# A change to a kernel

A Trainium2 kernel in raw Bass. Each change is traced through the code before it is run; then its result is given, and at the end why.

## The inputs

The reference program's inputs, by name, type and shape:

~~~text
x: float32 [8, 256, 128]
ctx_1024: float32 [8, 256, 128]
L0_xattn_Wq: float32 [128, 128]
L0_xattn_bq: float32 [128]
L0_xattn_Wk: float32 [128, 128]
L0_xattn_bk: float32 [128]
L0_xattn_Wv: float32 [128, 128]
L0_xattn_bv: float32 [128]
L0_xattn_Wo: float32 [128, 128]
L0_xattn_bo: float32 [128]
L0_ffn_gate_w: float32 [15, 128]
L0_ffn_fc1_w: float32 [15, 256, 128]
L0_ffn_fc1_b: float32 [15, 256]
L0_ffn_geglu_mult: float32 [15, 128]
L0_ffn_fc2_w: float32 [15, 128, 128]
L0_ffn_fc2_b: float32 [15, 128]
L0_ffn_s_fc1_w: float32 [512, 128]
L0_ffn_s_fc1_b: float32 [512]
L0_ffn_s_geglu_mult: float32 [256]
L0_ffn_s_fc2_w: float32 [128, 256]
L0_ffn_s_fc2_b: float32 [128]
~~~

## The kernel

This version passes the check below. Parts that the changes do not touch are left out, as marked.

~~~python
from contextlib import ExitStack
import numpy as np
import concourse.bass as bass
from concourse import mybir
F32 = mybir.dt.float32
BF16 = mybir.dt.bfloat16
I32 = mybir.dt.int32
U32 = mybir.dt.uint32
ACT = mybir.ActivationFunctionType
ALU = mybir.AluOpType
AX = mybir.AxisListType
P = 128
BATCHES, SEQ, D = 8, 256, 128
HEADS = 16
HD = D // HEADS
QT = SEQ // P
TILES = BATCHES * QT
E, TOPK, F, FS = 15, 3, 128, 256
SHARED = FS // F
EA = E + SHARED
SCALE = float(HD) ** -0.5
# ... lines 22 to 27 left out
T = BATCHES * SEQ
ROW = D + 2
REGION = T + P
UNIT = REGION // P
UNROLL = 4
SLOT_TILES = -(-(T * TOPK // P + E - 1) // UNROLL) * UNROLL
# ... lines 34 to 40 stand in the diff
K_ROWS = [(0, 0, 1), (1, 0, 1), (2, 0, 1), (3, 1, 1), (4, 1, 1), (5, 2, 1)]
QX_ROWS = [(0, 0, 2), (2, 0, 1)]
KX_ROWS = [(0, 0, 1), (1, 0, 1), (2, 1, 1)]
M_ROW = 6 * HD
S_SLOTS = [(0, 2), (2, 4), (4, 6), (6, 8), (8, 10), (10, 11), (11, 12)] + [(12, 12)] * 5
class Batch:
    def __init__(self, c, turn=None):
        self.c, self.turn = c, turn
    def __add__(self, n):
        return Batch(self.c + n, self.turn)
    @property
    def real(self):
        return 0 <= self.c < BATCHES
    @property
    def par(self):
        return self.c % 2
    def val(self, per, k):
        v = per * self.c + k
        return v if self.turn is None else self.turn * (2 * per) + v
    def half(self, per, k):
        v = per * (self.c // 2) + k
        return v if self.turn is None else self.turn * per + v
    def tile(self, width):
        v = self.c * width
        return v if self.turn is None else self.turn * (2 * width) + v
def steps(eng, step):
    for c in range(-3, 1):
        step(Batch(c))
    with eng.Fori(0, 2) as turn:
        step(Batch(1, turn))
# ... lines 71 to 76 stand in the diff
    with ExitStack() as ctx:
        def sb(name, shape, dt=F32):
            return ctx.enter_context(nc.sbuf_tensor(name, shape, dt))
        def ps(name):
            return ctx.enter_context(nc.psum_tensor(name, [P, BANK], F32))
        def sem(name):
# ... lines 83 to 85 left out
        o_bank = [ps("o_bank0"), ps("o_bank1")]
        m_bank = [ps("m_bank0"), ps("m_bank1")]
        parts_dram = nc.dram_tensor("parts_dram", [2, 2, 3, P, SEQ], BF16).ap()
        slots_dram = nc.dram_tensor("slots_dram", [(E + 1) * REGION, ROW], F32).ap()
        y_dram = nc.dram_tensor("y_dram", [TOPK * T, D], F32).ap()
        ident = sb("ident", [P, P])
# ... lines 92 to 106 left out
        w1 = sb("w1", [D, EA, 2 * F])
        b1 = sb("b1", [F, EA, 2])
        w2 = sb("w2", [F, EA, D])
        mult = sb("mult", [F, EA])
        b1_row = sb("b1_row", [P, E + 1, 2 * F])
        b2_row = sb("b2_row", [P, E + 1, D])
        before = sb("before", [P, P], BF16)
# ... lines 114 to 117 left out
        full = sb("full", [P, SEQ // HEADS])
        tile_no = sb("tile_no", [P, SLOT_TILES])
        own = sb("own", [P, 1])
        pad_rows = sb("pad_rows", [P, ROW])
# ... lines 122 to 216 left out
        def within(m, first, n, w):
            flat = m[:].rearrange("p h t -> p (h t)").bitcast(F32)
            return flat[:, first:first + n * w].rearrange("p (n w) -> p n w", w=w)
        lmax = sb("lmax", [P, TILES])
# ... lines 221 to 232 left out
        to_slot = sb("to_slot", [P, TILES, TOPK], I32)
        picked = sb("picked", [P, TILES, TOPK, E])
        weight = sb("weight", [P, TILES, TOPK])
# ... lines 236 to 239 left out
        ends = sb("ends", [E, 1])
        passed = sb("passed", [E, 2, SLOT_TILES], BF16)
        tile_e = sb("tile_e", [P, SLOT_TILES], I32)
        tile_row = sb("tile_row", [P, SLOT_TILES])
        tile_row_i = sb("tile_row_i", [P, SLOT_TILES], I32)
        slot_row = sb("slot_row", [P, SLOT_TILES])
        pad_at = sb("pad_at", [P, 16], I32)
        gelu = within(qy[0], 0, 4, SEQ)
        act_ = within(qy[0], 4 * SEQ, 4, SEQ)
        slots = within(qy[1], 0, UNROLL, ROW)
        hb = within(qy[1], UNROLL * ROW, UNROLL, 2 * F)
        sxT = within(ky[0], 0, UNROLL, P)
        ge = within(ky[0], UNROLL * P, UNROLL, F)
        ae = within(ky[0], 2 * UNROLL * P, UNROLL, F)
# ... lines 254 to 261 stand in the diff
        less_max = sem("less_max")
        exp_gate = sem("exp_gate")
        w2_scaled = sem("w2_scaled")
        iotas = sem("iotas")
        mask_ready = sem("mask_ready")
        ranked = sem("ranked")
# ... lines 268 to 281 left out
        slot_in = [sem(f"slot_in{u}") for u in range(UNROLL)]
        x_turned = sem("x_turned")
        sxT_evac = sem("sxT_evac")
        h_done = sem("h_done")
        hb_ready = sem("hb_ready")
        ge_done = sem("ge_done")
        a_done = sem("a_done")
        aT_done = sem("aT_done")
        aT_evac = sem("aT_evac")
        y_done = sem("y_done")
        home_step = sem("home_step")
        y_ready = sem("y_ready")
        y_taken = sem("y_taken")
        scattered = [sem(f"scattered{u}") for u in range(UNROLL)]
# ... lines 296 to 298 left out
        h_bank = s_bank + t_bank
        y_all = [m[:].rearrange("p h t -> p (h t)").bitcast(F32).rearrange("p (t d) -> p t d", d=D)
                 for m in (qx[0], kx[0], qx[1])]
        def reg_values(src, engine, top, why):
            return nc.values_load_multi_w_load_instructions(src, engines=[engine], min_val=0, max_val=top,
                                                            skip_runtime_bounds_check_because=why)[1]
        def rows(dram, par, which, first, n):
            return dram[par, which, first:first + n].rearrange("r (d h) t -> (r d) (h t)", h=HEADS)
        block = ctx.enter_context(nc.Block())
        @block.sync
        def _(sp):
# ... lines 310 to 325 left out
            def load(dst, which, table, par, done):
                for row, first, n in table:
                    sp.dma_start(dst[row * HD:(row + n) * HD].rearrange("p h t -> p (h t)"),
                                 rows(parts_dram, par, which, first, n)).then_inc(done, 16)
            def step(b):
                if (b + 1).real:
                    c, par = b + 1, (b + 1).par
                    if (b + -1).real:
                        sp.wait_ge(t_done, (b + -1).val(GROUPS, GROUPS))
                    else:
                        sp.wait_ge(y_zeroed, 4)
                    sp.wait_ge(parts_out[par], c.half(48, 48))
                    load(qy[par], 0, Q_ROWS, par, y_load[par])
                    load(ky[par], 1, K_ROWS, par, y_load[par])
                if (b + 3).real:
                    if (b + 1).real:
                        sp.wait_ge(v_done, (b + 1).val(1, 1))
                    sp.dma_start(ctxT[(b + 3).par][:], ins["ctxT"][:, bass.ds((b + 3).tile(SEQ), SEQ)]
                                 ).then_inc(ctx_in[(b + 3).par], 16)
                if (b + 2).real:
                    c, par = b + 2, (b + 2).par
                    sp.wait_ge(hi_ready, c.val(1, 1))
                    store_part(par, 0)
                    sp.wait_ge(mid_ready, c.val(1, 1))
                    store_part(par, 1)
                    sp.wait_ge(parts_out[par], c.half(48, 32))
                    if not b.real:
                        sp.wait_ge(x_zeroed, 4)
                    load(qx[par], 0, QX_ROWS, par, x_load[par])
                    load(kx[par], 1, KX_ROWS, par, x_load[par])
                    sp.wait_ge(lo_ready, c.val(1, 1))
                    store_part(par, 2)
                if b.c == -1:
                    sp.dma_start(w1[:], ins["w1T"]).then_inc(ffn_w_in, 16)
                    sp.dma_start(w2[:], ins["w2T"]).then_inc(ffn_w_in, 16)
                    sp.dma_start(b1[:], ins["b1"]).then_inc(ffn_w_in, 16)
                    sp.dma_start(mult[:], ins["mult"]).then_inc(ffn_w_in, 16)
                    sp.dma_start(b1_row[:].rearrange("p e f -> p (e f)"),
                                 ins["b1_row"].partition_broadcast(P)).then_inc(ffn_w_in, 16)
                    sp.dma_start(b2_row[:].rearrange("p e f -> p (e f)"),
                                 ins["b2_row"].partition_broadcast(P)).then_inc(ffn_w_in, 16)
            steps(sp, step)
            sp.wait_ge(iotas, IOTAS)
            sp.dma_start(slots_dram[E * REGION:E * REGION + P, :], pad_rows[:]).then_inc(padded, 16)
            sp.wait_ge(tables_ready, TABLES)
            at = reg_values(pad_at[0:1, 0:E], mybir.EngineType.SP, E * REGION, "a region has room for its rows")
            for e in range(E):
# ... lines 373 to 387 stand in the diff
                for k in range(TOPK):
                    sp.dma_start(y_all[k][:, c * n:(c + 1) * n, :], y_v[k, :, c * n:(c + 1) * n, :]).then_inc(y_in[c], 16)
            out_v = out.rearrange("b (j p) d -> p (b j) d", p=P)
            for c in range(CHUNKS):
                sp.wait_ge(combined, (c + 1) * n * TOPK)
                sp.dma_start(out_v[:, c * n:(c + 1) * n, :], x1_all[:, c * n:(c + 1) * n, :]).then_inc(out_done, 16)
            sp.wait_ge(out_done, 16 * CHUNKS)
        @block.tensor
        def _(pe):
            mm = nc.tensor.matmul
            def s_group(b, g):
# ... lines 399 to 409 left out
                mm(view[:, :, keys - P:], identb[:], mask_s[:, None, :].to_broadcast([P, len(heads), P]),
                   start=True, stop=True)
                for k, h in enumerate(heads):
                    last = mm(view[:, k, :], qx[b.par][:, h, tile * P:(tile + 1) * P], kx[b.par][:, h, 0:keys],
                              start=False, stop=True, skip_group_check=True)
                last.then_inc(s_done, 1)
            def t_group(b, g):
# ... lines 417 to 431 left out
                mm(view[:, :, 0:P], identb[:], mask_t[:, None, :].to_broadcast([P, len(heads), P]),
# ... lines 433 to 460 left out
            def qk_proj(b):
# ... lines 462 to 466 left out
                mm(m_bank[1][:, SEQ:2 * SEQ], wk[:], ctxT[b.par][:], start=True, stop=True).then_inc(qk_done, 1)
# ... lines 468 to 527 left out
            def step(b):
                for slot in range(GROUPS):
                    if (b + 1).real:
                        for g in range(*S_SLOTS[slot]):
                            s_group(b + 1, g)
                    if b.real:
                        t_group(b, slot)
                    if slot == 0 and (b + 2).real:
                        xn_transposes(b + 2)
                    if slot == 2 and (b + 2).real:
                        qk_proj(b + 2)
                    if slot == 3 and (b + -1).real:
                        o_transposes(b + -1)
                    if slot == 4 and (b + 1).real:
                        v_proj(b + 1)
                    if slot == 6 and (b + -1).real:
                        on_transposes(b + -1)
                    if slot == 8 and (b + -1).real:
                        out_proj(b + -1)
                    if slot == 9 and (b + 1).real:
                        m_transposes(b + 1)
                    if slot == 10 and (b + -1).real:
                        x1n_transposes(b + -1)
                    if slot == 11 and (b + -1).real:
                        gate_logits(b + -1)
                    if slot == 1 and (b + -1).real:
                        av_burst(b + -1, BURSTS - 1)
                    if slot % 2 and slot >= 3 and b.real:
                        av_burst(b, (slot - 3) // 2)
            steps(pe, step)
            def rank(r):
                t0, t1 = ROUNDS[r]
                view = m_bank[0][:, 0:(t1 - t0) * E].rearrange("p (t e) -> p t e", e=E)
                pe.wait_ge(mask_ready, r + 1)
                last = mm(view, before[:], mask_e[:, t0:t1, :], start=True, stop=True)
                for t in range(t1 - 1):
                    lo = max(t + 1, t0)
                    last = mm(view[:, lo - t0:, :], ones[:], mask_e[:, t:t + 1, :].to_broadcast([P, t1 - lo, E]),
# ... lines 566 to 569 left out
            for t in range(TILES):
                mm(m_bank[1][0:E, 0:16], mask_e[:, t, :], ones[:, 0:16], start=(t == 0), stop=(t == TILES - 1))
            for t in range(TILES):
                last = mm(m_bank[1][:, 16:16 + E], ones[:], mask_e[:, t, :], start=False, stop=True,
# ... lines 574 to 576 left out
            mm(o_bank[0][0:E, 0:16], upto[0:E, 0:E], n_tiles_b[:].to_broadcast([E, 16]), start=True, stop=True
               ).then_inc(ends_done, 1)
            pe.wait_ge(passed_ready, 1)
            mm(o_bank[1][:, 0:2 * SLOT_TILES], ones[0:E, :], passed[:].rearrange("p a j -> p (a j)"),
# ... lines 581 to 584 left out
            with pe.Fori(0, BATCHES // 2) as i:
                for k in range(2):
                    xc = x1nT_all[:, bass.ds((2 * i + k) * SEQ, SEQ)]
                    for h in range(SHARED):
                        n = 2 * k + h
                        pe.wait_ge(sh_a, 4 * i + 1)
                        mm(h_bank[n][:, 0:SEQ], w1[:, E + h, 0:F], xc, start=True, stop=True)
                        mm(h_bank[n][:, SEQ:], w1[:, E + h, F:], xc, start=True, stop=True).then_inc(sh_h_done, 1)
                for k in range(2):
                    pe.wait_ge(sh_a, 4 * i + 2 * k + 3)
                    pe.wait_ge(sh_added, 2 * i + k + 1)
                    for t in range(QT):
                        yb = o_bank[k][:, t * P:(t + 1) * P]
                        mm(yb, ones32[:], b2_row[0:1, E, :], start=True, stop=False)
                        for h in range(SHARED):
                            last = mm(yb, act_[:, 2 * k + h, t * P:(t + 1) * P], w2[:, E + h, :],
# ... lines 601 to 634 stand in the diff
            def step(b):
                for slot in range(GROUPS):
                    if b.real:
                        g = slot
                        act.wait_ge(t_done, b.val(GROUPS, g + 1))
                        if g >= 4:
                            act.wait_ge(av_done, b.val(BURSTS, (g - 4) // 2 + 1))
                        elif (b + -1).real:
# ... lines 643 to 645 left out
                    if slot == 0 and (b + 2).real:
# ... lines 647 to 649 left out
                        nc.scalar.activation(xnT[:], m_bank[0][:, 0:SEQ], ACT.Identity).then_inc(xnT_evac, 1)
                    if slot == 2 and (b + 2).real:
# ... lines 652 to 654 left out
                        for k, bias in enumerate((bq, bk)):
                            nc.scalar.activation(qk32[:, k, :], m_bank[1][:, k * SEQ:(k + 1) * SEQ], ACT.Identity,
                                                 bias=bias[:]).then_inc(qk_evac, 1)
                    if slot == 2 and (b + -1).real:
                        act.wait_ge(av_done, (b + -1).val(BURSTS, BURSTS))
                        nc.scalar.activation(o_sb[:], o_bank[(b + -1).par][:], ACT.Identity).then_inc(o_evac, 1)
                    if slot == 6 and (b + -1).real:
                        act.wait_ge(onT_done, (b + -1).val(1, 1))
                        nc.scalar.activation(onT[:], m_bank[0][:, 0:SEQ], ACT.Identity).then_inc(onT_evac, 1)
                    if slot == 9 and (b + 1).real:
# ... lines 665 to 667 left out
                        nc.scalar.activation(mT[:], m_bank[0][:].bitcast(BF16)[0:3 * HEADS, 0:SEQ],
                                             ACT.Identity).then_inc(mT_evac, 1)
# ... lines 670 to 676 left out
                    if slot == 10 and (b + -1).real:
                        act.wait_ge(x1nT_done, (b + -1).val(1, 1))
                        for dst in (x1nT[:], x1nT_all[:, bass.ds((b + -1).tile(SEQ), SEQ)]):
                            nc.scalar.activation(dst, m_bank[1][:, 0:SEQ], ACT.Identity).then_inc(x1nT_evac, 1)
                        nc.scalar.activation(rows_all[:, bass.ds((b + -1).tile(QT), QT), 0:D], x1n[:],
                                             ACT.Identity).then_inc(x1n_saved, 1)
            steps(act, step)
            for r, (t0, t1) in enumerate(ROUNDS):
                act.wait_ge(less_max, r + 1)
                nc.scalar.activation(probs_e[:, t0:t1, 0:E], probs_e[:, t0:t1, 0:E], ACT.Exp).then_inc(exp_gate, 1)
            act.wait_ge(ffn_w_in, 16 * 6)
            with act.Fori(0, BATCHES // 2) as i:
                for n in range(4):
                    act.wait_ge(sh_h_done, 4 * i + n + 1)
# ... lines 691 to 716 stand in the diff
            for i in range(2):
                flat = ky[i][:].rearrange("p h t -> p (h t)").bitcast(F32)
                nc.vector.memset(flat, 0.0).then_inc(ky_zero, 1)
                dve.wait_ge(ky_zero, i + 1)
                nc.vector.memset(flat[32:64], ones_pair).then_inc(y_zeroed, 1)
            nc.vector.memset(probs_e[:], -1.0).then_inc(ky_zero, 1)
# ... lines 723 to 742 left out
            def tiles_of(arr, b):
                return [arr[:, bass.ds(b.tile(QT) + t, 1), :].rearrange("p o d -> p (o d)") for t in range(QT)]
            def step(b):
                for slot in range(GROUPS):
# ... lines 747 to 755 left out
                    if slot == 4 and (b + -1).real:
                        c = b + -1
                        dve.wait_ge(oT_done, c.val(1, 1))
                        view = m_bank[0][:].rearrange("p (g w) -> p g w", w=32)
                        nc.vector.reciprocal(rden[:], view[:, :, 2 * HD:4 * HD:HD]).then_inc(recip_done, 1)
                        dve.wait_ge(recip_done, c.val(1, 1))
                        nc.vector.tensor_tensor(
                            on[:].rearrange("p t (g i d) -> p (t g) i d", i=2, d=HD),
                            view[:, :, 0:2 * HD].rearrange("p g (i d) -> p g i d", d=HD),
                            rden[:, :, :, None].to_broadcast([P, QT * 8, 2, HD]), ALU.mult).then_inc(norm_done, 1)
                    if slot == 5 and (b + 1).real:
# ... lines 767 to 772 left out
                        for i in range(2):
                            nc.vector.tensor_tensor(
# ... lines 775 to 777 left out
                                ALU.add).then_inc(v_evac, 1)
# ... lines 779 to 782 left out
                    if slot == 7 and (b + 3).real:
                        c = b + 3
                        first = (x_in, 16) if c.c == 0 else (x_rest_in, 16)
                        layer_norm_stats(tiles_of(x_all, c), stats1, mv1, ln1_stats, ln1_mv, c, first)
                    if slot == 8 and (b + 3).real:
# ... lines 788 to 791 left out
                        for t, src in enumerate(tiles_of(x_all, c)):
                            nc.vector.tensor_scalar(xn[:, t, :], src, mv1[:, t, 0:1], rstd1[:, t:t + 1],
                                                    ALU.subtract, ALU.mult).then_inc(xn_ready, 1)
                    if slot == 9 and (b + -1).real:
# ... lines 796 to 798 left out
                        nc.vector.tensor_tensor(
                            x1_all[:, bass.ds(c.tile(QT), QT), :], m_bank[1][:, 0:QT * D].rearrange("p (t d) -> p t d", d=D),
                            x_all[:, bass.ds(c.tile(QT), QT), :], ALU.add).then_inc(x1_ready, 1)
                        layer_norm_stats(tiles_of(x1_all, c), stats2, mv2, ln2_stats, ln2_mv, c,
                                         (x1_ready, c.val(1, 1)))
                    if slot == 10 and (b + -1).real:
# ... lines 805 to 808 left out
                        for t, src in enumerate(tiles_of(x1_all, c)):
                            nc.vector.tensor_scalar(x1n[:, t, :], src, mv2[:, t, 0:1], rstd2[:, t:t + 1],
                                                    ALU.subtract, ALU.mult).then_inc(x1n_ready, 1)
# ... lines 812 to 823 left out
            def choose(r):
# ... lines 825 to 832 left out
                nc.vector.tensor_tensor(pe_, lg, wide(lmax), ALU.subtract).then_inc(less_max, 1)
# ... lines 834 to 849 left out
                chained(nc.vector.tensor_reduce(wsum[:, ts], pe_, AX.X, ALU.add))
                chained(nc.vector.tensor_scalar(wsum[:, ts], wsum[:, ts], 1e-20, None, ALU.add))
                chained(nc.vector.reciprocal(winv[:, ts], wsum[:, ts]))
                nc.vector.tensor_tensor(comb[:, ts, :], pe_, wide(winv), ALU.mult)
                dve.wait_ge(ranked, r + 1)
                dve.wait_ge(iotas, IOTAS)
                chained(nc.vector.tensor_tensor(
                    place[:, ts, :], m_bank[0][:, 0:n * E].rearrange("p (t e) -> p t e", e=E),
                    place0[:, None, :].to_broadcast([P, n, E]), ALU.add))
                chained(nc.vector.tensor_tensor(place[:, ts, :], place[:, ts, :], marked[:, ts, 0:E], ALU.mult))
# ... lines 860 to 862 left out
                nc.vector.tensor_scalar(rows_all[:, ts, D + 1:], top_place[:, ts, 1:2], -1.0, None, ALU.add)
                nc.vector.tensor_scalar(to_slot[:, ts, :], top_place[:, ts, 0:TOPK], -1.0, None, ALU.add
                                        ).then_inc(offs_ready, 1)
                chained(nc.vector.tensor_tensor(
                    picked[:, ts], place[:, ts, None, :].to_broadcast([P, n, TOPK, E]),
                    top_place[:, ts, 0:TOPK, None].to_broadcast([P, n, TOPK, E]), ALU.is_equal))
                chained(nc.vector.tensor_tensor(
                    picked[:, ts], picked[:, ts], comb[:, ts, None, :].to_broadcast([P, n, TOPK, E]), ALU.mult))
                nc.vector.tensor_reduce(weight[:, ts, :], picked[:, ts], AX.X, ALU.add)
# ... lines 872 to 874 left out
            chained(nc.vector.tensor_tensor(tile_ge[:], m_bank[1][0:E, 0:16], full[0:E, :], ALU.is_gt))
            chained(nc.vector.tensor_reduce(n_tiles[:], tile_ge[:], AX.X, ALU.add))
            nc.vector.tensor_copy(n_tiles_b[:], n_tiles[:]).then_inc(n_ready, 1)
            nc.vector.tensor_scalar(skip[:], n_tiles[:], -1.0, float(UNIT), ALU.mult, ALU.add)
            nc.vector.scalar_tensor_tensor(out=pad_at[:, 0:E], in0=m_bank[1][:, 16:16 + E], scalar=-1.0, in1=place0[:],
                                           op0=ALU.add, op1=ALU.add).then_inc(tables_ready, 1)
            dve.wait_ge(ends_done, 1)
            chained(nc.vector.tensor_copy(ends[:], o_bank[0][0:E, 0:1]))
            nc.vector.tensor_scalar(passed[:, 0, :], tile_no[0:E, :], ends[:], None, ALU.is_ge)
            nc.vector.tensor_scalar(passed[:, 1, :], tile_no[0:E, :], ends[:], skip[:], ALU.is_ge, ALU.mult
                                    ).then_inc(passed_ready, 1)
            dve.wait_ge(tiles_known, 1)
            nc.vector.tensor_copy(tile_e[:], o_bank[1][:, 0:SLOT_TILES])
            chained(nc.vector.tensor_tensor(tile_row[:], o_bank[1][:, SLOT_TILES:2 * SLOT_TILES], tile_no[:], ALU.add))
            chained(nc.vector.tensor_scalar(tile_row[:], tile_row[:], float(E * UNIT), float(P), ALU.min, ALU.mult))
            nc.vector.tensor_copy(tile_row_i[:], tile_row[:]).then_inc(tables_ready, 1)
            nc.vector.tensor_scalar(slot_row[:], tile_row[:], own[:], None, ALU.add).then_inc(tables_ready, 1)
            dve.wait_ge(ffn_w_in, 16 * 6)
            for e in range(EA):
# ... lines 894 to 902 stand in the diff
                    nc.vector.scalar_tensor_tensor(out=act_[:, n, :], in0=h_bank[n][:, 0:SEQ], scalar=b1[:, E + n % 2, 0:1],
                                                   in1=gelu[:, n, :], op0=ALU.add, op1=ALU.mult).then_inc(sh_a, 1)
                for k in range(2):
                    dve.wait_ge(sh_y_done, 2 * i + k + 1)
# ... lines 907 to 949 stand in the diff
                for k in range(TOPK):
                    for t in range(c * n, (c + 1) * n):
                        if k:
                            dve.wait_ge(combined, c * n * TOPK + (k - 1) * n + t - c * n + 1)
                        nc.vector.scalar_tensor_tensor(out=x1_all[:, t, :], in0=y_all[k][:, t, :],
                                                       scalar=weight[:, t, k:k + 1], in1=x1_all[:, t, :],
                                                       op0=ALU.mult, op1=ALU.add).then_inc(combined, 1)
        @block.gpsimd
        def _(pool):
            g = nc.gpsimd
            for k, m in enumerate((ident, identb)):
                g.memset(m[:], 0.0).then_inc(const_zero, 1)
                pool.wait_ge(const_zero, k + 1)
                g.affine_select(out=m[:], in_=m[:], compare_op=ALU.not_equal, fill=1.0, base=0,
                                pattern=[[-1, P]], channel_multiplier=1).then_inc(consts, 1)
            for k, (m, step_, mult_) in enumerate(((mask_s, -1, 1), (mask_t, 1, -1))):
                g.memset(m[:], 0.0).then_inc(const_zero, 1)
                pool.wait_ge(const_zero, k + 3)
                g.affine_select(out=m[:], in_=m[:], compare_op=ALU.is_ge, fill=MASKED, base=0,
                                pattern=[[step_, P]], channel_multiplier=mult_).then_inc(consts, 1)
# ... lines 970 to 977 left out
            g.memset(ones[:], 1.0).then_inc(iotas, 1)
            g.memset(ones32[:], 1.0).then_inc(iotas, 1)
            for k, (m, first) in enumerate(((before, -1), (upto, 0))):
                g.memset(m[:], 1.0).then_inc(const_zero, 1)
                pool.wait_ge(const_zero, k + 5)
                g.affine_select(out=m[:], in_=m[:], compare_op=ALU.is_ge, fill=0.0, base=first,
                                pattern=[[1, P]], channel_multiplier=-1).then_inc(iotas, 1)
# ... lines 985 to 991 stand in the diff
            pool.wait_ge(const_zero, 8)
            g.memset(pad_rows[:, D:D + 1], NOBODY).then_inc(iotas, 1)
            def rstd(b, mv, ve, out_, s_mv, s_ve, s_out):
                pool.wait_ge(s_mv, b.val(QT, QT))
                g.tensor_tensor(ve[:], mv[:, :, 1], eps[:], ALU.add).then_inc(s_ve, 1)
# ... lines 997 to 1000 left out
            def step(b):
                if b.c == -3:
                    for i in range(2):
                        g.memset(qy[i][:].rearrange("p h t -> p (h t)").bitcast(F32), 0.0).then_inc(y_zeroed, 1)
                        g.memset(vaug[i][:], 0.0).then_inc(v_ones, 1)
                    pool.wait_ge(v_ones, 2)
                    for i in range(2):
                        for k in range(2):
                            v = vaug[i][:].rearrange("p t (g i) w -> p (t g) (i w)", i=2)
                            g.memset(v[:, :, k * 40 + 2 * HD:k * 40 + 2 * HD + 1], 1.0).then_inc(v_ones, 1)
                if (b + 2).real:
                    c = b + 2
                    par = c.par
                    pool.wait_ge(hi_ready, c.val(1, 1))
                    g.tensor_tensor(rest[:], qk32[:], parts[par][:, 0], ALU.subtract).then_inc(rest_ready, 1)
                    pool.wait_ge(mid_ready, c.val(1, 1))
                    g.tensor_tensor(parts[par][:, 2], rest[:], parts[par][:, 1], ALU.subtract).then_inc(lo_ready, 1)
                if (b + 3).real:
                    c = b + 3
                    rstd(c, mv1, ve1, rstd1, ln1_mv, ln1_ve, ln1_rstd)
                if (b + 1).real:
                    c = b + 1
                    pool.wait_ge(s_reduced, c.val(GROUPS, GROUPS))
                    if b.real:
                        pool.wait_ge(mT_done, b.val(1, 1))
                    g.tensor_tensor(cut(0), negm[:], zero32[:], ALU.add).then_inc(mcut, 1)
                    pool.wait_ge(mcut, c.val(3, 1))
                    g.tensor_tensor(mrest[:], negm[:], cut(0), ALU.subtract).then_inc(mcut, 1)
                    pool.wait_ge(mcut, c.val(3, 2))
                    g.tensor_tensor(cut(1), mrest[:], zero32[:], ALU.add).then_inc(mcut, 1)
                    pool.wait_ge(mcut, c.val(3, 3))
                    g.tensor_tensor(cut(2), mrest[:], cut(1), ALU.subtract).then_inc(msplit, 1)
                if (b + 1).real:
                    c = b + 1
                    xs = x_all[:, bass.ds(c.tile(QT), QT), :]
                    pool.wait_ge(xn_ready, c.val(QT, QT))
                    g.tensor_tensor(xs, xs, bo[:], ALU.add).then_inc(xb_ready, 1)
                if (b + -1).real:
                    rstd(b + -1, mv2, ve2, rstd2, ln2_mv, ln2_ve, ln2_rstd)
            pool.wait_ge(attn_w_in, 16 * 11)
            steps(pool, step)
            pool.wait_ge(iotas, IOTAS)
            for r, (t0, t1) in enumerate(ROUNDS):
                pool.wait_ge(offs_ready, r + 1)
                pool.wait_ge(x1n_saved, t1 // QT)
                for t in range(t0, t1):
                    for k in range(TOPK):
# ... lines 1048 to 1061 stand in the diff
_HOST = {
    "x": lambda a: a["x"],
    "ctxT": lambda a: a["ctx_1024"].reshape(BATCHES * SEQ, D).T,
    "WqT": lambda a: by_dim(a["L0_xattn_Wq"]).T,
    "WkT": lambda a: by_dim(a["L0_xattn_Wk"]).T,
    "WvT": lambda a: a["L0_xattn_Wv"].T,
    "WoT": lambda a: a["L0_xattn_Wo"].T,
# ... lines 1069 to 1072 left out
    "gateT": lambda a: a["L0_ffn_gate_w"].T,
    "w1T": lambda a: _stack(a["L0_ffn_fc1_w"].reshape(E, 2, F, D), a["L0_ffn_s_fc1_w"].reshape(2, SHARED, F, D)
                            .transpose(1, 0, 2, 3)).transpose(3, 0, 1, 2).reshape(D, EA, 2 * F),
    "b1": lambda a: _stack(a["L0_ffn_fc1_b"].reshape(E, 2, F), a["L0_ffn_s_fc1_b"].reshape(2, SHARED, F)
                           .transpose(1, 0, 2)).transpose(2, 0, 1),
    "w2T": lambda a: _stack(a["L0_ffn_fc2_w"], a["L0_ffn_s_fc2_w"].reshape(D, SHARED, F).transpose(1, 0, 2))
    .transpose(2, 0, 1),
    "mult": lambda a: _stack(a["L0_ffn_geglu_mult"], a["L0_ffn_s_geglu_mult"].reshape(SHARED, F)).T,
    "b1_row": lambda a: _stack(a["L0_ffn_fc1_b"].reshape(1, -1).T, a["L0_ffn_s_fc1_b"].reshape(-1, 1)[0:2 * F]).T,
    "b2_row": lambda a: _stack(a["L0_ffn_fc2_b"], a["L0_ffn_s_fc2_b"].reshape(1, D)).reshape(1, (E + 1) * D),
# ... lines 1083 to 1085 left out
def _stack(a, b):
    return np.concatenate([a, b], axis=0)
# ... lines 1088 to 1100 left out
~~~

## The check

Each version is built for the chip and then run in the instruction-level simulator with its race detector on. The run must end, and the outputs must be finite and agree with the reference within bounds. A version can fail by a data race, a semaphore race, a deadlock, NaN or inf, wrong values, a read of memory that it has not written, or a refusal by the build. The simulator fills memory that was never written with NaN and refuses most reads of bytes that still belong to an earlier tile.

## Change 1, to the kernel above

~~~diff
--- before.py
+++ after.py
@@ -34,7 +34,7 @@
 BODIES = SLOT_TILES // UNROLL
 CHUNKS = 4
 ROUNDS = [(0, 16)]
-IOTAS = 10
+IOTAS = 9
 TABLES = 3
 NOBODY = 1.0e6
 Q_ROWS = [(0, 0, 3), (3, 0, 2), (5, 0, 1)]
@@ -71,6 +71,24 @@
         step(Batch(2, turn))
     for c in range(5, BATCHES + 1):
         step(Batch(c))
+class Group:
+    def __init__(self, c, turn=None):
+        self.c, self.turn = c, turn
+    def __add__(self, n):
+        return Group(self.c + n, self.turn)
+    @property
+    def real(self):
+        return 0 <= self.c < BODIES
+    def val(self, per, k):
+        v = per * self.c + k
+        return v if self.turn is None else self.turn * per + v
+def group_steps(eng, step, first, full):
+    for c in range(first, full):
+        step(Group(c))
+    with eng.Fori(0, BODIES - 1 - full) as turn:
+        step(Group(full, turn))
+    for c in range(BODIES - 1, BODIES + 1):
+        step(Group(c))
 def head_of(r, i, j):
     return 8 * r + 2 * j + i
 def build(nc, ins, out):
@@ -254,8 +272,7 @@
         aeT = within(ky[0], 3 * UNROLL * P, UNROLL, P)
         ye = within(ky[1], 0, UNROLL, D)
         which_k = sb("which_k", [P, UNROLL])
-        home_f = sb("home_f", [P, UNROLL])
-        nowhere = sb("nowhere", [P, 1], I32)
+        home_f = sb("home_f", [P, SLOT_TILES])
         home = sb("home", [P, UNROLL], I32)
         held = sb("held", [P, SLOT_TILES])
         seq = sem("gate_math")
@@ -373,15 +390,19 @@
                 sp.dma_start(slots_dram[bass.ds(at[e], P), :], pad_rows[:]).then_inc(padded, 16)
             sp.wait_ge(padded, 16 * (E + 1))
             sp.wait_ge(dispatched, 16 * TILES * TOPK)
-            with sp.Fori(0, BODIES) as i:
-                row = reg_values(tile_row_i[0:1, bass.ds(UNROLL * i, UNROLL)], mybir.EngineType.SP, E * REGION,
+            def load_group(g):
+                row = reg_values(tile_row_i[0:1, bass.ds(g.val(UNROLL, 0), UNROLL)], mybir.EngineType.SP, E * REGION,
                                  "the last region's first row is the maximum")
                 for u in range(UNROLL):
-                    sp.wait_ge(x_turned, UNROLL * i + u + 1)
-                    sp.wait_ge(home_step, 3 * i + 3)
+                    if (g + -1).real:
+                        sp.wait_ge(x_turned, (g + -1).val(UNROLL, u + 1))
+                        sp.wait_ge(home_step, (g + -1).val(3, 3))
                     sp.dma_start(slots[:, u, :], slots_dram[bass.ds(row[u], P), :]).then_inc(slot_in[u], 16)
+            load_group(Group(0))
+            with sp.Fori(0, BODIES - 1) as turn:
+                load_group(Group(1, turn))
             for u in range(UNROLL):
-                sp.wait_ge(scattered[u], 16 * (BODIES + 1))
+                sp.wait_ge(scattered[u], 16 * BODIES)
             y_v = y_dram.rearrange("(k t p) d -> k p t d", k=TOPK, p=P)
             n = TILES // CHUNKS
             for c in range(CHUNKS):
@@ -601,34 +622,54 @@
                                       start=False, stop=(h == SHARED - 1))
                     last.then_inc(sh_y_done, 1)
             pe.wait_ge(sh_added, 2 + BATCHES)
-            with pe.Fori(0, BODIES) as i:
-                ex = reg_values(tile_e[0:1, bass.ds(UNROLL * i, UNROLL)], mybir.EngineType.PE, E, "counts at most E ends")
+            def experts_at(g, eng):
+                return reg_values(tile_e[0:1, bass.ds(g.val(UNROLL, 0), UNROLL)], eng, E, "counts at most E ends")
+            def step(g):
+                now, prev, nxt = g, g + -1, g + 1
+                ex = experts_at(now, mybir.EngineType.PE) if now.real else None
+                ex_prev = experts_at(prev, mybir.EngineType.PE) if prev.real else None
                 def turn_x(u):
-                    pe.wait_ge(slot_in[u], 16 * i + 16)
-                    nc.tensor.transpose(m_bank[u // 2][:, (u % 2) * P:(u % 2 + 1) * P], slots[:, u, 0:D], ident[:]).then_inc(x_turned, 1)
+                    if nxt.real:
+                        if now.real and u == 0:
+                            pe.wait_ge(sxT_evac, now.val(2, 2))
+                        pe.wait_ge(slot_in[u], nxt.val(16, 16))
+                        nc.tensor.transpose(m_bank[0][:, u * P:(u + 1) * P], slots[:, u, 0:D], ident[:]
+                                            ).then_inc(x_turned, 1)
                 def fc1(u):
-                    pe.wait_ge(sxT_evac, 2 * i + u // 2 + 1)
-                    mm(h_bank[u][:, 0:2 * F], sxT[:, u, :],
-                       w1[:, bass.ds(ex[u], 1), :].rearrange("p o f -> p (o f)"), start=True, stop=True).then_inc(h_done, 1)
+                    if now.real:
+                        pe.wait_ge(sxT_evac, now.val(2, u // 2 + 1))
+                        if prev.real:
+                            pe.wait_ge(hb_ready, prev.val(UNROLL, u + 1))
+                        mm(h_bank[u][:, 0:2 * F], sxT[:, u, :], w1[:, bass.ds(ex[u], 1), :].rearrange("p o f -> p (o f)"),
+                           start=True, stop=True).then_inc(h_done, 1)
                 def turn_a(u):
-                    pe.wait_ge(a_done, UNROLL * i + u + 1)
-                    nc.tensor.transpose(m_bank[u % 2][:, 0:P], ae[:, u, :], ident[:]).then_inc(aT_done, 1)
+                    if prev.real:
+                        pe.wait_ge(a_done, prev.val(UNROLL, u + 1))
+                        nc.tensor.transpose(m_bank[1][:, (u % 2) * P:(u % 2 + 1) * P], ae[:, u, :], ident[:]
+                                            ).then_inc(aT_done, 1)
                 def fc2(u):
-                    pe.wait_ge(aT_evac, UNROLL * i + u + 1)
-                    pe.wait_ge(y_taken, UNROLL * i + u + 1)
-                    mm(o_bank[u % 2][:, 0:D], aeT[:, u, :],
-                       w2[:, bass.ds(ex[u], 1), :].rearrange("p o f -> p (o f)"), start=True, stop=True).then_inc(y_done, 1)
+                    if prev.real:
+                        pe.wait_ge(aT_evac, prev.val(2, u // 2 + 1))
+                        if (prev + -1).real and u % 2 == 0:
+                            pe.wait_ge(y_taken, (prev + -1).val(UNROLL, u + 2))
+                        mm(o_bank[u // 2][:, (u % 2) * D:(u % 2 + 1) * D], aeT[:, u, :],
+                           w2[:, bass.ds(ex_prev[u], 1), :].rearrange("p o f -> p (o f)"), start=True, stop=True
+                           ).then_inc(y_done, 1)
+                fc1(0)
+                turn_a(0)
+                turn_a(1)
+                fc1(1)
                 for u in range(UNROLL):
                     turn_x(u)
-                fc1(0)
-                fc1(1)
                 fc1(2)
-                turn_a(0)
+                fc2(0)
+                fc2(1)
+                turn_a(2)
+                turn_a(3)
                 fc1(3)
-                fc2(0)
-                for u in range(1, UNROLL):
-                    turn_a(u)
-                    fc2(u)
+                fc2(2)
+                fc2(3)
+            group_steps(pe, step, -1, 2)
         @block.scalar
         def _(act):
             act.wait_ge(attn_w_in, 16 * 11)
@@ -691,26 +732,37 @@
                     act.wait_ge(sh_a, 4 * i + 1)
                     nc.scalar.activation(gelu[:, n, :], h_bank[n][:, SEQ:], ACT.Gelu,
                                          bias=b1[:, E + n % 2, 1:2]).then_inc(sh_gelu, 1)
-            with act.Fori(0, BODIES) as i:
+            def step(g):
+                now, prev, nxt = g, g + -1, g + 1
                 def evac_x(k):
-                    act.wait_ge(x_turned, UNROLL * i + 2 * k + 2 + UNROLL)
-                    nc.scalar.activation(sxT[:, 2 * k:2 * k + 2, :], m_bank[k][:, 0:2 * P].rearrange("p (u q) -> p u q", u=2),
-                                         ACT.Identity).then_inc(sxT_evac, 1)
+                    if nxt.real:
+                        act.wait_ge(x_turned, nxt.val(UNROLL, UNROLL))
+                        if now.real:
+                            act.wait_ge(h_done, now.val(UNROLL, 2 * k + 2))
+                        nc.scalar.activation(sxT[:, 2 * k:2 * k + 2, :],
+                                             m_bank[0][:, 2 * k * P:(2 * k + 2) * P].rearrange("p (u q) -> p u q", u=2),
+                                             ACT.Identity).then_inc(sxT_evac, 1)
                 def gelu_e(u):
-                    act.wait_ge(hb_ready, UNROLL * i + u + 1)
-                    nc.scalar.activation(ge[:, u, :], hb[:, u, F:], ACT.Gelu).then_inc(ge_done, 1)
-                def evac_a(u):
-                    act.wait_ge(aT_done, UNROLL * i + u + 1)
-                    nc.scalar.activation(aeT[:, u, :], m_bank[u % 2][:, 0:P], ACT.Identity).then_inc(aT_evac, 1)
+                    if now.real:
+                        act.wait_ge(hb_ready, now.val(UNROLL, u + 1))
+                        nc.scalar.activation(ge[:, u, :], hb[:, u, F:], ACT.Gelu).then_inc(ge_done, 1)
+                def evac_a(k):
+                    if prev.real:
+                        act.wait_ge(aT_done, prev.val(UNROLL, 2 * k + 2))
+                        if (prev + -1).real:
+                            act.wait_ge(y_done, (prev + -1).val(UNROLL, 2 * k + 2))
+                        nc.scalar.activation(aeT[:, 2 * k:2 * k + 2, :],
+                                             m_bank[1][:, 0:2 * P].rearrange("p (u q) -> p u q", u=2),
+                                             ACT.Identity).then_inc(aT_evac, 1)
+                gelu_e(0)
+                evac_a(0)
+                gelu_e(1)
                 evac_x(0)
+                gelu_e(2)
+                evac_a(1)
+                gelu_e(3)
                 evac_x(1)
-                gelu_e(0)
-                gelu_e(1)
-                gelu_e(2)
-                evac_a(0)
-                gelu_e(3)
-                for u in range(1, UNROLL):
-                    evac_a(u)
+            group_steps(act, step, -1, 2)
         @block.vector
         def _(dve):
             ones_pair = float(np.uint32(0x3F803F80).view(np.float32))
@@ -894,9 +946,6 @@
                 nc.vector.tensor_scalar(w2[:, e, :], w2[:, e, :], mult[:, e:e + 1], None, ALU.mult).then_inc(w2_scaled, 1)
             nc.vector.memset(lmax[:, 0:1], 0.0).then_inc(sh_a, 1)
             nc.vector.memset(lmax[:, 1:2], 0.0).then_inc(sh_added, 2)
-            nc.vector.memset(lmax[:, 2:3], 0.0).then_inc(x_turned, UNROLL)
-            nc.vector.memset(lmax[:, 3:4], 0.0).then_inc(home_step, 3)
-            nc.vector.memset(lmax[:, 8:9], 0.0).then_inc(y_taken, 2)
             with dve.Fori(0, BATCHES // 2) as i:
                 for n in range(4):
                     dve.wait_ge(sh_gelu, 4 * i + n + 1)
@@ -907,43 +956,70 @@
                     tile = x1_all[:, bass.ds((2 * i + k) * QT, QT), :]
                     nc.vector.tensor_tensor(tile, o_bank[k][:, 0:QT * D].rearrange("p (t d) -> p t d", d=D), tile,
                                             ALU.add).then_inc(sh_added, 1)
-            with dve.Fori(0, BODIES) as i:
-                ex = reg_values(tile_e[0:1, bass.ds(UNROLL * i, UNROLL)], mybir.EngineType.DVE, E, "counts at most E ends")
+            def step(g):
+                now, prev, nxt = g, g + -1, g + 1
+                def experts_at(at):
+                    return reg_values(tile_e[0:1, bass.ds(at.val(UNROLL, 0), UNROLL)], mybir.EngineType.DVE, E,
+                                      "counts at most E ends")
+                ex = experts_at(now) if now.real else None
+                ex_prev = experts_at(prev) if prev.real else None
                 def bias1(u):
-                    dve.wait_ge(h_done, UNROLL * i + u + 1)
-                    nc.vector.tensor_tensor(hb[:, u, :], h_bank[u][:, 0:2 * F],
-                                            b1_row[:, bass.ds(ex[u], 1), :].rearrange("p o f -> p (o f)"),
-                                            ALU.add).then_inc(hb_ready, 1)
+                    if now.real:
+                        dve.wait_ge(h_done, now.val(UNROLL, u + 1))
+                        if prev.real and u == 0:
+                            dve.wait_ge(a_done, prev.val(UNROLL, UNROLL))
+                        nc.vector.tensor_tensor(hb[:, u, :], h_bank[u][:, 0:2 * F],
+                                                b1_row[:, bass.ds(ex[u], 1), :].rearrange("p o f -> p (o f)"),
+                                                ALU.add).then_inc(hb_ready, 1)
                 def geglu(u):
-                    dve.wait_ge(ge_done, UNROLL * i + u + 1)
-                    nc.vector.tensor_tensor(ae[:, u, :], hb[:, u, 0:F], ge[:, u, :], ALU.mult).then_inc(a_done, 1)
+                    if now.real:
+                        dve.wait_ge(ge_done, now.val(UNROLL, u + 1))
+                        if prev.real:
+                            dve.wait_ge(aT_done, prev.val(UNROLL, u + 1))
+                        nc.vector.tensor_tensor(ae[:, u, :], hb[:, u, 0:F], ge[:, u, :], ALU.mult).then_inc(a_done, 1)
                 def bias2(u):
-                    dve.wait_ge(y_done, UNROLL * i + u + 1)
-                    dve.wait_ge(scattered[u], 16 * i + 16)
-                    nc.vector.tensor_tensor(ye[:, u, :], o_bank[u % 2][:, 0:D],
-                                            b2_row[:, bass.ds(ex[u], 1), :].rearrange("p o f -> p (o f)"),
-                                            ALU.add).then_inc(y_taken, 1)
-                    if u == 0:
-                        dve.wait_ge(home_step, 3 * i + 6)
-                    nc.vector.tensor_copy(home[:, u:u + 1], home_f[:, u:u + 1]).then_inc(y_ready, 1)
+                    if prev.real:
+                        dve.wait_ge(y_done, prev.val(UNROLL, u // 2 * 2 + 2))
+                        if (prev + -1).real:
+                            dve.wait_ge(scattered[u], prev.val(16, 0))
+                        nc.vector.tensor_tensor(ye[:, u, :], o_bank[u // 2][:, (u % 2) * D:(u % 2 + 1) * D],
+                                                b2_row[:, bass.ds(ex_prev[u], 1), :].rearrange("p o f -> p (o f)"),
+                                                ALU.add).then_inc(y_taken, 1)
+                        nc.vector.tensor_copy(home[:, u:u + 1], home_f[:, bass.ds(prev.val(UNROLL, u), 1)]
+                                              ).then_inc(y_ready, 1)
+                def home_op(k):
+                    if not nxt.real:
+                        return
+                    at = bass.ds(nxt.val(UNROLL, 0), UNROLL)
+                    if k == 0:
+                        dve.wait_ge(x_turned, nxt.val(UNROLL, UNROLL))
+                        if now.real:
+                            dve.wait_ge(home_step, now.val(3, 3))
+                        op = nc.vector.tensor_tensor(which_k[:], slots[:, :, D + 1], slot_row[:, at], ALU.subtract)
+                    elif k == 1:
+                        dve.wait_ge(home_step, nxt.val(3, 1))
+                        op = nc.vector.tensor_scalar(which_k[:], which_k[:], 1.0, -1.0, ALU.min, ALU.max)
+                    else:
+                        dve.wait_ge(home_step, nxt.val(3, 2))
+                        op = nc.vector.scalar_tensor_tensor(out=home_f[:, at], in0=which_k[:], scalar=float(T),
+                                                            in1=slots[:, :, D], op0=ALU.mult, op1=ALU.add)
+                    op.then_inc(home_step, 1)
                 bias1(0)
                 bias1(1)
-                nc.vector.tensor_tensor(which_k[:], slots[:, :, D + 1], slot_row[:, bass.ds(UNROLL * i, UNROLL)],
-                                        ALU.subtract).then_inc(home_step, 1)
                 geglu(0)
-                dve.wait_ge(home_step, 3 * i + 4)
-                nc.vector.tensor_scalar(which_k[:], which_k[:], 1.0, -1.0, ALU.min, ALU.max).then_inc(home_step, 1)
                 bias1(2)
-                dve.wait_ge(home_step, 3 * i + 5)
-                nc.vector.scalar_tensor_tensor(out=home_f[:], in0=which_k[:], scalar=float(T), in1=slots[:, :, D],
-                                               op0=ALU.mult, op1=ALU.add).then_inc(home_step, 1)
                 geglu(1)
+                home_op(0)
+                bias2(0)
+                home_op(1)
+                bias2(1)
+                home_op(2)
+                geglu(2)
                 bias1(3)
-                geglu(2)
-                bias2(0)
+                bias2(2)
+                bias2(3)
                 geglu(3)
-                for u in range(1, UNROLL):
-                    bias2(u)
+            group_steps(dve, step, -1, 2)
             n = TILES // CHUNKS
             for c in range(CHUNKS):
                 dve.wait_ge(y_in[c], 16 * TOPK)
@@ -985,7 +1061,6 @@
             g.iota(place0[:], pattern=[[REGION, E]], base=1, channel_multiplier=0, **kw).then_inc(iotas, 1)
             g.iota(full[:], pattern=[[P, SEQ // HEADS]], base=0, channel_multiplier=0, **kw).then_inc(iotas, 1)
             g.iota(tile_no[:], pattern=[[1, SLOT_TILES]], base=0, channel_multiplier=0, **kw).then_inc(iotas, 1)
-            g.iota(nowhere[:], pattern=[[1, 1]], base=TOPK * T, channel_multiplier=0).then_inc(iotas, 1)
             g.iota(own[:], pattern=[[1, 1]], base=0, channel_multiplier=1, **kw).then_inc(iotas, 1)
             g.iota(rows_all[:, :, D], pattern=[[P, TILES]], base=T, channel_multiplier=1, **kw).then_inc(const_zero, 1)
             g.memset(pad_rows[:], 0.0).then_inc(const_zero, 1)
@@ -1048,14 +1123,11 @@
                         g.indirect_dma_start(out=slots_dram, out_offset=bass.IndirectOffsetOnAxis(
                             ap=to_slot[:, t, k:k + 1].bitcast(U32), axis=0), in_=rows_all[:, t, :],
                             in_offset=None).then_inc(dispatched, 16)
-            for u in range(UNROLL):
-                g.indirect_dma_start(out=y_dram, out_offset=bass.IndirectOffsetOnAxis(
-                    ap=nowhere[:].bitcast(U32), axis=0), in_=pad_rows[:, 0:D], in_offset=None,
-                    bounds_check=TOPK * T - 1, oob_is_err=False).then_inc(scattered[u], 16)
             with pool.Fori(0, BODIES) as i:
                 for u in range(UNROLL):
-                    pool.wait_ge(y_ready, UNROLL * i + u + 1)
-                    g.tensor_tensor(held[:, bass.ds(UNROLL * i + u, 1)], own[:], own[:], ALU.add)
+                    if u % 2 == 0:
+                        pool.wait_ge(y_ready, UNROLL * i + u + 2)
+                        g.tensor_tensor(held[:, bass.ds(UNROLL * i + u, 1)], own[:], own[:], ALU.add)
                     g.indirect_dma_start(out=y_dram, out_offset=bass.IndirectOffsetOnAxis(
                         ap=home[:, u:u + 1].bitcast(U32), axis=0), in_=ye[:, u, :], in_offset=None,
                         bounds_check=TOPK * T - 1, oob_is_err=False).then_inc(scattered[u], 16)
~~~

### Trace

1. The hunks, in order.
   - `IOTAS` goes from 10 to 9.
   - New `Group` and `group_steps`.
   - `home_f` grows to [P, SLOT_TILES]; `nowhere` goes.
   - SP: `load_group`, with final wait `16 * BODIES`.
   - PE: a three-stage step over `m_bank`, `h_bank`, `o_bank`.
   - ACT: `evac_x`, `gelu_e` and paired `evac_a`.
   - DVE: the seeds of `x_turned`, `home_step` and `y_taken` go; `bias1`, `geglu`, `bias2`, `home_op` are pipelined.
   - Pool: the `nowhere` iota and the seeding scatters go; one `y_ready` wait per pair.

2. Constants. SLOT_TILES = ceil((48+14)/4)*4 = 64, so BODIES = 16. `group_steps(…, -1, 2)` runs c = -1, 0, 1, then 13 loop trips for c = 2..14, then 15 and 16. In the loop `real` is judged at c = 2: prev 1, prev-1 = 0 and nxt 3 are all real. That is right for 2..14, where nxt reaches 15. `val` gives turn*per + per*c + k. SP runs group 0, then 15 trips for 1..15.

3. IOTAS. Printed increments were ones, ones32, before, upto, place0, full, tile_no, nowhere, own, pad_rows: ten. With `nowhere` gone there are nine, which agrees.

4. Can group 0's load hit live data, now that the seeds are gone? `slots` lies in `qy[1]`. SP first waits `tables_ready` and `dispatched`. The tables follow PE's count matmuls, issued after attention on PE, and matmuls complete in order. The shared experts use `gelu` and `act_` in `qy[0]`. `slots` plus `hb` take 520 + 1024 = 1544 floats of `qy[1]`, and `hb` is not touched before PE passes `sh_added` 10. Closed. Group 1 waits x_turned 1..4 and home_step 3, so both readers of `slots` are done.

5. `m_bank[0]`. `turn_x` writes four 128-column parts, 512 fp32, exactly one bank. ACT reads after `x_turned` nxt.val(4,4), so all four are finished. The next `turn_x(0)` waits `sxT_evac` now.val(2,2): in step 0 that is 2, both evacuations from step -1. In step 14 it is 30. PE and ACT never share the bank.

6. `sxT`. `evac_x(k)` overwrites parts 2k and 2k+1 after `h_done` now.val(4,2k+2), so `fc1` has read them. `fc1(u)` waits `sxT_evac` now.val(2,u//2+1). Ordered both ways.

7. `m_bank[1]`: does `turn_a(2)` write while ACT reads? It carries no wait of its own for this. Ahead of it on PE stands `fc2(0)`, waiting `aT_evac` prev.val(2,1), which is `evac_a(0)`. The next step's `turn_a(0)` follows `fc2(2)`, which waited for prev.val(2,2). `evac_a(k)` waits for both transposes of its pair. No collision.

8. `o_bank`. `fc2(0)` waits `y_taken` (prev-1).val(4,2), so both DVE reads of bank 0 are over; `fc2(2)` waits for val(4,4). `bias2(u)` waits `y_done` for the whole pair, 2 or 4. Does `start=True` on the second half spoil the first? The Trainium skill's PSUM page says that flag clears bits, not data, and each half is one complete matmul. Values stand. `aeT` is overwritten only after `y_done` (prev-1).val(4,2k+2).

9. `h_bank`, `hb`, `ge`, `ae`. `fc1(u)` waits `hb_ready` prev.val(4,u+1). `bias1(0)` waits `a_done` prev.val(4,4), covering all earlier readers of `hb` and `ge`; `gelu_e` waits on `hb_ready` that follows it. `geglu(u)` overwrites `ae[u]` after `aT_done` prev.val(4,u+1).

10. `home_f`, `which_k`. `home_op(0)` waits `home_step` now.val(3,3) before rewriting `which_k`; ops 1 and 2 wait 3n+1 and 3n+2. The copy in `bias2` reads prev's columns, produced two steps before. For the last group, is 48 of `home_step` awaited? `home_op` returns early in step 15, so nobody waits for 48. The write was in step 14, before `geglu(3)` on DVE. Step 15's `bias1(0)` waits `a_done` 60, which that `geglu(3)` raises on completion. The Trainium skill calls the Vector queue strict FIFO, with a next op held by the pipeline drain, and asks for a semaphore or one intervening op for a same-engine read; here a later instruction's completion has been awaited. That closes it.

11. Scatters. `bias2(u)` waits `scattered[u]` 16*prev before writing `ye[u]` and `home[u]`: in step 2, 16; in step 16, 240. Pool waits `y_ready` 4i+2 for the first pair and 4i+4 for the second; `y_ready` rises on the copy, after the `ye` add on the same queue. Per u one scatter is in flight, so the count is unambiguous. Total 256 = `16 * BODIES`. The unwritten `held` columns have no printed reader.

12. Deadlock, a middle step g. PE `fc1(0)`, `turn_a(0..1)` and `fc1(1)` need results of step g-1. `turn_x` needs loads gated by x_turned and home_step of group g, both from step g-1. `fc1(2)` needs `evac_x(1)` of g-1. `fc2(0)` needs `evac_a(0)`, behind `gelu_e(0)`, which needs only `bias1(0)`. DVE `bias1(2)` needs `fc1(2)`, and `geglu(1)` needs `gelu_e(1)`. `home_op(0)` needs `turn_x`. `bias2(0)` needs `fc2(1)`. `geglu(2)` needs `gelu_e(2)`, behind `evac_x(0)`, met by x_turned and `h_done` 2. `bias1(3)` needs `fc1(3)` after `turn_a(3)`, met by old `a_done`. `bias2(2)` needs `evac_a(1)`, behind `gelu_e(2)`. `geglu(3)` needs `gelu_e(3)` after `bias1(3)`. No cycle. Step -1 holds only `turn_x`, `evac_x` and `home_op`; step 16 has `turn_a`, `fc2`, `evac_a` and `bias2`, with waits already producible.

13. Legality. GpSimd touches no PSUM; every new VectorE instruction has at most one PSUM input; outputs stay in one bank. `tile_e` was written before DVE's `sh_added`, so PE's register loads follow it. PE and DVE now load about 32 expert values over the printed bodies, against 4 before. Whether the register pool holds them is not stated; the Trainium skill does not say.

14. Weighing. No ordering fault was found. The riskiest new access is `turn_a(2)` into `m_bank[1]` during an evacuation, closed by `fc2(0)` waiting on `aT_evac`; next is the last `home_f` read, closed by `a_done` 60. What remains is register pressure at build time. The forecast is a pass.

Verdict before the run: it passes the check (chance of passing: 82 in 100).

### Result

The version passed the check.

## Why change 1 passed

A near version failed with a data race:

~~~text
PsumBankConflict: PSUM bank conflict (core 0): PE WRITE(m_bank0) and the earlier Activation READ(m_bank0) both use PSUM bank 6, partitions 0-31, and nothing orders them: the earlier instruction is Activation instruction #195 and engine PE is only synchronized with Activation instructions through #194.
Prior Instruction I-2815 : ACT Activation wait:S[x_turned]>=4 out=[dt.float32@ky0_set+256:[[2048, 128], [1, 256]]] in=[dt.float32@m_bank0_set+256:[[512, 128], [1, 256]], 0, 1, 0] func=ActivationFunctionType.Identity  update:S[sxT_evac]++1
[cut]
~~~

From that version to this one:

~~~diff
--- before.py
+++ after.py
@@ -631,4 +631,6 @@
                 def turn_x(u):
                     if nxt.real:
+                        if now.real and u == 0:
+                            pe.wait_ge(sxT_evac, now.val(2, 2))
                         pe.wait_ge(slot_in[u], nxt.val(16, 16))
                         nc.tensor.transpose(m_bank[0][:, u * P:(u + 1) * P], slots[:, u, 0:D], ident[:]
~~~

The easiest place to break is `m_bank[0]`. `turn_x` fills its whole 512-column bank for the next group, while ACT empties the current group from it in two halves. Ahead of `turn_x(0)` on PE stand `fc1(0)`, `turn_a(0)`, `turn_a(1)` and `fc1(1)`. Of these only the two `fc1` calls wait on `sxT_evac`, at `now.val(2, u // 2 + 1)`, which is `now.val(2, 1)`: the first half. Their waits on `hb_ready` and `a_done` concern the previous group. `fc1(2)`, which waits for the second half, comes after `turn_x`. So only `pe.wait_ge(sxT_evac, now.val(2, 2))` orders `evac_x(1)` before the overwrite.

The near version lacks exactly that line and the `if` above it. Its message shows ACT reading `m_bank0_set+256`, 256 columns, under `S[x_turned]>=4`: this is `evac_x(1)` of group 0, writing the second half of `sxT`. PE is "only synchronized with Activation instructions through #194", and the read is #195, as a wait for the first evacuation alone would leave it. The PE instruction is cut from the message; it is likely `turn_x(0)` of step 0. There the restored wait asks for 2.

The rule is that PE and ACT accesses to one PSUM bank and quadrant must be ordered. It comes from the message, and the PSUM page of the Trainium skill states it too.

On a chip. No chip run of this version is shown, and a pass in the simulator leaves that open.

The trace in hindsight. The forecast was right. Step 5 decided it: it names the wait on `now.val(2,2)` and its values, 2 in step 0 and 30 in step 14, both of which recount correctly. It did not say that `fc1(1)` covers only the first half, and step 14 ranked `turn_a(2)` as riskier. The pass settles step 13's open doubt about register loads, 32 values per engine against 4, as far as this build goes. Step 3's ten `iotas` increments all stand in printed lines, and the run agrees with the nine that remain.

To carry over. When a pipelined loop refills a whole PSUM bank that another engine empties in parts, check that the writer waits for the last part before its first write; a wait for an earlier part, ahead of it on the queue, does not cover the rest.
